# A change to a kernel

A Trainium2 kernel in raw Bass. Each change is traced through the code before it is run; then its result is given, and at the end why.

## The inputs

From the reference program:

~~~python
kernel_name = 'mk_adaln_d2_jaxref_r8_0a9a56'
~~~

The reference program's inputs, by name, type and shape:

~~~text
L0_attn_x: float32 [4, 512, 128]
L0_attn_Wqkv: float32 [384, 128]
L0_attn_Wout: float32 [128, 128]
L0_attn_bout: float32 [128]
L0_ffn_rms_w: float32 [128]
L0_ffn_gate_w: float32 [8, 128]
L0_ffn_W1: float32 [8, 128, 512]
L0_ffn_b1: float32 [8, 512]
L0_ffn_W2: float32 [8, 512, 128]
L0_ffn_b2: float32 [8, 128]
L0_c: float32 [4, 128]
L0_wmod: float32 [128, 768]
L1_attn_past_states: float32 [2, 1, 256, 128]
L1_attn_Wq: float32 [128, 128]
L1_attn_bq: float32 [128]
L1_attn_Wk: float32 [128, 128]
L1_attn_bk: float32 [128]
L1_attn_Wv: float32 [128, 128]
L1_attn_bv: float32 [128]
L1_attn_Wo: float32 [128, 128]
L1_attn_bo: float32 [128]
L1_attn_Wrq: float32 [128, 128]
L1_attn_brq: float32 [128]
L1_attn_Wrk: float32 [128, 128]
L1_attn_brk: float32 [128]
L1_attn_Wrv: float32 [128, 128]
L1_attn_brv: float32 [128]
L1_attn_Wg: float32 [256, 128]
L1_attn_bg: float32 [128]
L1_ffn_Wg: float32 [128, 8]
L1_ffn_W1: float32 [8, 128, 512]
L1_ffn_W3: float32 [8, 128, 512]
L1_ffn_W2: float32 [8, 512, 128]
L1_c: float32 [4, 128]
L1_wmod: float32 [128, 768]
~~~

## The kernel

This version passes the check below. Parts that the changes do not touch are left out, as marked.

~~~python
from contextlib import ExitStack
import concourse.bass as bass
from concourse import mybir
F32 = mybir.dt.float32
F32R = mybir.dt.float32r
BF16 = mybir.dt.bfloat16
I32 = mybir.dt.int32
U32 = mybir.dt.uint32
ALU = mybir.AluOpType
ACT = mybir.ActivationFunctionType
# ... lines 11 to 17 stand in the diff
BR = {"qkv": (0, 384), "o0": (384, 128), "o1": (512, 128), "rq": (640, 128), "rkv": (768, 256), "g": (1024, 128)}
# ... lines 19 to 26 stand in the diff
GROUP_OF = tuple(tuple(g for q in range(3) for g in range(len(GROUPS[l])) if q in GROUPS[l][g]) for l in range(2))
ROWS = tuple(tuple(sum(TILES_OF[q] for q in qs) for qs in GROUPS[l]) for l in range(2))
FULL = tuple((128 * 2 * sum(TILES_OF[:q + 1]) - 127 * E + 127) // 128 for q in range(2))
MOST = (128 * 2 * sum(TILES_OF) + 127 * E) // 128
OLD = (128 * 2 * sum(TILES_OF[:2]) + 127 * E) // 128 - FULL[1]
SLOTS = (tuple(n + E - 1 for n in ROWS[0]), (FULL[0], FULL[1] - FULL[0], MOST - FULL[1]))
OFF = (0, FULL[0], FULL[1])
PER, SPARE = 16, 24
# ... lines 35 to 40 left out
ROW = 132
ST_TAKES = ("mT",)
CLAMPED = "VectorE has bounded the numbers by the last expert or tile before it writes them"
LAG = 2
# ... lines 45 to 51 stand in the diff
ZERO_PARTS = [(0, g, j) for g in range(2) for j in range(0, SLOTS[0][g], 8)] + [(1, 0, E * PER + j) for j in range(0, SPARE, 8)]
L0_UNITS = [("L0", b, b, g) for b in range(NB) for g in range(4)]
L1_SEQ = [("self", 0), ("self", 1), ("rec", 0), ("self", 2), ("rec", 1), ("self", 3), ("rec", 2), ("rec", 3)]
L1_UNITS = [(kind, k, b, g) for k, (kind, b) in enumerate(L1_SEQ) for g in range(4)]
# ... lines 56 to 67 stand in the diff
def in_turn(*gens):
    for g in gens:
        yield from g
def slow(g):
    for _ in g:
# ... lines 73 to 91 left out
def xs_loads(l, c):
    return sum(chunk_tiles(1, k) if l else 1 for k in range(c % 4, c + 1, 4))
# ... lines 94 to 102 stand in the diff
    return next((m for m in range(n - 1, -1, -1) if weight_set(l, m) == weight_set(l, n)), None)
def v_at(g):
    return VG * g - 16 * (g % 2)
def plan():
    order, flags = [], set()
    def do(*phase):
        order.append(phase)
# ... lines 110 to 118 left out
    def prep_qkv(l, b, k):
        do("xh", l, b)
        yield from wait(2)
        do("hT", l, b)
        yield
# ... lines 124 to 130 stand in the diff
            for b in range(NB):
                do("scb", l, b)
# ... lines 133 to 147 left out
        for what in ("Va1", "Kbd2"):
# ... lines 149 to 158 left out
    def qprep(l, u, unit):
        do("ldq", l, u)
        yield
    def front(l, u, unit):
# ... lines 163 to 175 left out
        yield from wait(AFTER_MAX[l])
        do("mT", l, u)
        flags.add(("shifted", l, u))
# ... lines 179 to 185 stand in the diff
            if l == 0:
                for j in range(4):
# ... lines 188 to 212 left out
    def epi0(b):
        do("oT0", b)
        yield
        do("proj0", b)
        if b < 3:
            yield
# ... lines 219 to 234 stand in the diff
        do("gate", b)
        yield
        do("half", b)
# ... lines 238 to 245 left out
    def token_rows(l, b):
        gap = 1 if b == 3 else 2
        yield from ln_stats(f"rows{l}{b}", [b], gap)
        for part in ("rows", "rowsC", "rowsS"):
            do(part, l, b)
            if b < 3 or part == "rowsS":
                yield
        if l == 0:
            do("rms", b)
            yield
            do("rmsum", b)
            yield from wait(gap + 3 if b < 3 else gap)
            do("rmsrec", b)
        yield from wait(3)
        do("rowsT", l, b)
        yield from wait(2 if b < 3 else 1)
        do("logits", l, b)
        yield
    def route(l, q):
# ... lines 265 to 309 left out
        for ph in chain:
# ... lines 311 to 360 left out
        ns, tiles, chunks, where = SLOTS[l][0], TILES[l], CHUNKS[l], CHUNK_OF[l]
# ... lines 362 to 405 left out
    def leftovers():
        for q in (1, 2):
            for n in range(TILES_OF[q]):
                do("gather", 0, q, n)
                yield from wait(2)
        for b in (2, 3):
            yield from wait(6)
            yield from slow(combine(0, b))
        for t in range(4):
            yield
            do("clearRV", t)
            do("clearkst", t)
        do("past1")
    def prep_next():
        while ("sum", 0, 0) not in flags:
            yield
        yield from ln_stats("next", [0], 3)
        do("xh", 1, 0)
# ... lines 424 to 433 stand in the diff
    def past_prep():
        do("past0")
        yield
        do("pastT")
        yield
        for t in range(4):
            do("pastkv", t)
            yield
        do("past2")
    def past_keys():
        for g in range(4):
            do("pastK", g)
            yield from wait((6, 14, 4, 4)[g])
    def modulation(b):
        do("modsgn", 1, b)
        yield
# ... lines 450 to 455 stand in the diff
        hops = (wait(n) for n in HOPS)
        do("oTr", b, k)
        yield from next(hops)
# ... lines 459 to 505 left out
    def wiping():
        for k in range(E):
            do("wipe", k)
            yield from wait(16)
    def pipeline(l, units, prep, fast):
        starts = {}
# ... lines 512 to 518 stand in the diff
            starts.setdefault(step, []).append(slow(g))
        for step, g in fast:
            starts.setdefault(step, []).append(g)
        play(starts)
# ... lines 523 to 532 left out
    do("clear", "Kbd0")
    do("clear", "Kbd1")
# ... lines 535 to 548 stand in the diff
             + [(at["ln", b], ln_stats(f"b{b}", [b], 2)) for b in range(1, NB)] + [(6, constants())],
             [(0, clearing()), (at["route", 0], in_turn(token_rows(0, 0), token_rows(0, 1), route(0, 0))),
              (at["route", 1], in_turn(epi0(2), token_rows(0, 2), route(0, 1))), (at["first"], first_tokens(0)),
              (at["experts"], experts(0)),
# ... lines 553 to 569 stand in the diff
                                 (at["route", 1], in_turn(token_rows(1, 2), route(1, 1))),
# ... lines 571 to 579 stand in the diff
    return ph[0] in ST_TAKES
class Waits:
    def __init__(self, eng):
        self.eng, self.had = eng, {}
    def wait_ge(self, s, v):
        if v > self.had.get(s.name, 0):
            self.eng.wait_ge(s, v)
            self.had[s.name] = v
def program(nc, d):
    with ExitStack() as ctx:
        base = (nc.sbuf_base + 63) // 64 * 64
        top = [base]
        def sem(name):
            return ctx.enter_context(nc.semaphore(name))
        def at(name, shape, dt, off):
            return nc.alloc_sbuf_tensor_at(name, shape, dt, offset=off)
# ... lines 596 to 608 left out
        ident = sb("ident", [128, 128])
# ... lines 610 to 617 stand in the diff
        back8, marks16 = iotas[:, 0:E], iotas[:, 8:24]
        rowno = iotas[:, 64:88]
        mask_off = top[0]
# ... lines 621 to 625 left out
        wo = [sb("wo0", [128, 128])]
        wqkv1_off = top[0]
        wqkv.append(sb("wqkv1", [128, 384]))
        wo.append(sb("wo1", [128, 128]))
# ... lines 630 to 634 left out
        wrq = sb("wrq", [128, 128])
        wrkv = sb("wrkv", [128, 256])
        wg = sb("wg", [128, 2, 128])
# ... lines 638 to 652 left out
        RKT = at("RKT", [128, 4, 512], F32R, fw0)
        QK0 = top[0]
# ... lines 655 to 666 stand in the diff
        Et = [sb(f"Et{i}", [128, 2, 512]) for i in range(4)]
        rv0 = top[0]
# ... lines 669 to 673 left out
        hT = sb("hT", [128, 512])
# ... lines 675 to 682 left out
        oT = sb("oT", [128, 512])
        outs0 = top[0]
        outs = [sb(f"outs{i}", [128, 512]) for i in range(2)]
        kst = at("kst", [128, 4, 512], F32, outs0)
        outT0 = top[0]
        outT = [sb(f"outT{i}", [128, 512]) for i in range(2)]
# ... lines 689 to 704 left out
        ffns = []
# ... lines 706 to 804 left out
        Xd1 = nc.dram_tensor("Xd1", ((E * PER + SPARE) * 128, ROW), F32, kind="Internal").ap()
        Yd = [nc.dram_tensor(f"Yd0{g}", (SLOTS[0][g] * 128, D), F32, kind="Internal").ap() for g in range(2)]
        Dq = [nc.dram_tensor(f"Dq{i}", (H, 32, 512), F32, kind="Internal").ap() for i in range(2)]
        Dk = [nc.dram_tensor(f"Dk{i}", (H, 32, 512), F32, kind="Internal").ap() for i in range(2)]
# ... lines 809 to 813 left out
        units = [L0_UNITS, L1_UNITS]
        def number(*names):
            return {ph: n for n, ph in enumerate(ph for ph in order if ph[0] in names)}
        def before(ph, *names):
            return sum(p[0] in names for p in order[:spot_of[ph]])
# ... lines 819 to 835 left out
        n_split = number("split")
        n_ksplit = {ph: n for n, ph in enumerate(p for p in order if p[0] == "split" and (p[1] == 0 or L1_SEQ[p[3]][0] == "self"))}
# ... lines 838 to 840 left out
        L1_KEYS = [u for u, unit in enumerate(L1_UNITS) if unit[0] != "rec"]
        def earlier(ph, names, same):
            return next((p for p in order[:spot_of[ph]][::-1] if p[0] in names and same(p)), None)
# ... lines 844 to 856 stand in the diff
            return k_staged, 48 * (n_ksplit["split", l, (k, L1_SEQ[k][1])[l], k] + 1)
        def has_keys(l, k):
            return l == 0 or L1_SEQ[k][0] == "self"
# ... lines 860 to 871 stand in the diff
        def filled(ph):
            return n_misc[ph] + 1
        def taken(ph):
            return (dve_took, n_dve[ph] + 1) if by_vector(ph) else (act_took, n_act[ph] + 1)
# ... lines 876 to 887 stand in the diff
        q_high, k_high, q_low, k_low = sem("q_high"), sem("k_high"), sem("q_low"), sem("k_low")
        xs_in = [[sem(f"xs_in{l}{i}") for i in range(4)] for l in range(2)]
        y_stored = [[sem(f"y_stored{l}{i}") for i in range(4)] for l in range(2)]
        scattered = [[sem(f"scattered{l}{g}") for g in range(len(SLOTS[l]))] for l in range(2)]
        gathered = [[sem(f"gathered{l}{b}") for b in range(NB)] for l in range(2)]
        out_stored = sem("out_stored")
        misc_full, act_took, dve_took = sem("misc_full"), sem("act_took"), sem("dve_took")
        mx_full, mx_red = sem("mx_full"), sem("mx_red")
        st_full, exp_done = sem("st_full"), sem("exp_done")
        pv_half, pvs_done = sem("pv_half"), sem("pvs_done")
        hid1_full, hid3_full, y_full = sem("hid1_full"), sem("hid3_full"), sem("y_full")
        silu_done, h_done, y_out = sem("silu_done"), sem("h_done"), sem("y_out")
# ... lines 900 to 903 left out
        norm_done, res_done, comb_done = sem("norm_done"), sem("res_done"), sem("comb_done")
# ... lines 905 to 908 left out
        dve_step, pool_step = sem("dve_step"), sem("pool_step")
        rows_set, squares_done = sem("rows_set"), sem("squares_done")
        z_mc, z_v, z_kbd, z_ones, z_zero = sem("z_mc"), sem("z_v"), sem("z_kbd"), sem("z_ones"), sem("z_zero")
# ... lines 912 to 948 left out
        L0_TILES = len(TILES[0])
# ... lines 950 to 954 left out
        def _(e):
            sp = Waits(e)
            def load(key, out, src):
                e.dma_start(out, src).then_inc(ld[key], 16)
            for ph in order:
                what, a = ph[0], ph[1:]
                if what == "begin":
                    load("x0", x[:, 0:4, :], d["x"][0].rearrange("(t p) n -> p t n", p=128))
                    load("id", ident[:, :], d["ident"])
                    load("brow", brf[:, :], d["brow"])
                    load("cols2", cols2[:, :], d["cols2"])
                    for i in range(2):
# ... lines 967 to 995 stand in the diff
                    n = q_no(l, u)
                    sp.wait_ge(ld[f"rows{k % 2}"], 32)
                    sp.wait_ge(*q_stored(l, k))
                    if n >= NQ:
                        l_, u_ = (0, n - NQ) if n - NQ < 16 else (1, n - NQ - 16)
                        sp.wait_ge(st_full, n_st["st", l_, u_, 3, 3] + 1)
                    if l and 0 < u < NQ:
                        sp.wait_ge(y_full, before(("between",), "output"))
                        sp.wait_ge(comb_done, before(("between",), "combine"))
# ... lines 1005 to 1008 left out
                elif what == "ldk":
                    l, u = a
                    kind, k, b, g = units[l][u]
                    slot = n_ksplit["split", l, b, k] % 2
                    sp.wait_ge(ld[f"rows{slot}"], 32)
                    sp.wait_ge(*k_stored(l, k))
                    if l == 0:
                        if u >= 3:
                            sp.wait_ge(st_full, n_st["st", 0, u - 3, 3, 3] + 1)
                        else:
                            sp.wait_ge(z_kbd, u + 1)
                        for j in range(4):
                            e.dma_start(Kbd[u % 3][32 * j:32 * j + 32, j, :].bitcast(F32), Dk[slot][4 * g + j, :, :]
# ... lines 1022 to 1037 stand in the diff
                    e.dma_start(xh[:, :].rearrange("p (s n) -> p s n", s=4),
                                d["past"].rearrange("q o (c p) n -> p (q o c) n", p=128)).then_inc(ld["past"], 16)
                elif what == "loadx":
# ... lines 1041 to 1043 left out
                    for part in range(g + 1) if l else (g,):
                        sp.wait_ge(scattered[l][part], 16 * ROWS[l][part] * (l + 1))
# ... lines 1046 to 1056 left out
                    _, ids = nc.values_load_multi_w_load_instructions(
                        ffns[1].ids[0:1, OFF[g] + j:OFF[g] + j + m], engines=[mybir.EngineType.SP], min_val=0,
                        max_val=E * PER + SPARE - 1)
                    for t in range(m):
                        rows = Xd1.rearrange("(s p) n -> p s n", p=128)[:, bass.ds(ids[t], 1), :]
# ... lines 1062 to 1082 left out
            def settle(ins):
                nonlocal steps
                ins.then_inc(pool_step, 1)
                steps += 1
                pool.wait_ge(pool_step, steps)
# ... lines 1088 to 1257 left out
        def _(e):
# ... lines 1259 to 1264 left out
            def load(key, out, src):
                e.dma_start(out, src).then_inc(ld[key], 16)
            def evict(ph, out, func=ACT.Copy, **kw):
                act.wait_ge(misc_full, filled(ph))
                e.activation(out, bank(ph)[:, :], func, **kw).then_inc(act_took, 1)
            for ph in order:
                what, a = ph[0], ph[1:]
# ... lines 1272 to 1277 stand in the diff
                    act.wait_ge(ld["wqkv0"], 16)
                    load("mask", maskw[:, :], d["mask"])
                    load("wm0r", wmod[0][:, 256:768], d["wmod0"][:, 256:768])
# ... lines 1281 to 1296 left out
                elif what == "zeros":
# ... lines 1298 to 1300 left out
                    wide = (D, ROW)[l]
                    e.dma_start((Xd1 if l else Xd0[g]).rearrange("(s p) n -> p s n", p=128)[:, j:j + m, :],
                                zero[:, 0:wide].unsqueeze(1).broadcast_to([128, m, wide])).then_inc(zeroed[l], 16)
                elif what == "wipe":
                    k, = a
                    blank, rows = 128 * E * PER, 128 * PER
# ... lines 1307 to 1321 left out
                elif what == "w1":
                    act.wait_ge(pv_half, 2 * before(ph, "pv"))
                    act.wait_ge(misc_full, before(ph, *MISC))
                    act.wait_ge(comb_done, before(ph, "combine"))
# ... lines 1326 to 1336 stand in the diff
                    if n:
                        act.wait_ge(q_staged, 48 * n)
                    if l == 0:
                        evict(ph, Xq[:, :])
                    else:
                        act.wait_ge(ld["bcol"], 16)
# ... lines 1343 to 1367 left out
                elif what == "mT":
                    l, u = a
                    rows = 64 if units[l][u][0] == "rec" else 32
# ... lines 1371 to 1376 left out
                elif what == "st":
                    l, u, c, j = a
                    s = n_st[ph]
                    q0 = 128 * c if l == 0 else 0
# ... lines 1381 to 1383 left out
                    e.activation(Et[s // 2 % 4][:, j % 2, q0:512], bank(ph)[:, q0:512], ACT.Exp,
                                 scale=SCALE).then_inc(exp_done, 1)
# ... lines 1386 to 1399 left out
                elif what == "outs":
                    b, = a
                    if b >= 2:
                        act.wait_ge(blend_done, n_blend["blend", b - 2, L1_SEQ.index(("rec", b - 2))] + 1)
                    else:
                        act.wait_ge(misc_full, filled(("pastK", 3)))
                    evict(ph, outs[b % 2][:, :])
                elif what == "outT":
# ... lines 1408 to 1414 stand in the diff
                    l, b = a
                    gone = oT_let_go(ph)
                    if gone is not None:
                        act.wait_ge(gone[0], gone[1])
                    if l == 0:
                        act.wait_ge(ld["rms"], 16)
# ... lines 1421 to 1508 left out
        def _(e):
# ... lines 1510 to 1518 left out
            def turn(src, n=4):
                for t in range(n):
                    ins = nc.tensor.transpose(bank(ph)[:, t * 128:(t + 1) * 128], src(t), ident[:, :])
                ins.then_inc(misc_full, 1)
# ... lines 1523 to 1538 left out
            for ph in order:
# ... lines 1540 to 1546 left out
                if what == "modcol":
                    l, = a
                    pe.wait_ge(sc_done, 1)
                    pe.wait_ge(ld[f"wm{l}"], 16)
                    for i in range(2):
                        ins = nc.tensor.matmul(bank(ph)[:, 4 * i:4 * i + 4], wmod[l][:, i * 128:(i + 1) * 128],
                                               sc[:, 4 * l:4 * l + 4], start=True, stop=True)
# ... lines 1554 to 1559 stand in the diff
                    l, b = a
                    pe.wait_ge(scb_done, n_scb["scb", l, b] + 1)
                    pe.wait_ge(ld[("wm0r", "wm1")[l]], 16)
                    nc.tensor.matmul(bank(ph)[:, :], scb[:, 4 * l + b, :], wmod[l][:, 256:768],
                                     start=True, stop=True).then_inc(misc_full, 1)
                elif what == "hT":
                    l, b = a
# ... lines 1567 to 1572 stand in the diff
                    pe.wait_ge(ld[f"wqkv{l}"], 16)
                    n0 = 0 if what == "pq" else 128
                    nc.tensor.matmul(bank(ph)[:, :], wqkv[l][:, n0:n0 + 128], hT[:, :], start=True, stop=True).then_inc(misc_full, 1)
# ... lines 1576 to 1587 left out
                elif what == "mT":
                    l, u = a
                    pe.wait_ge(mcol_done, n_mcol["mcol", l, u] + 1)
                    nc.tensor.transpose(bank(ph)[:, 0:128], Mc[l][u % 2][:, :], ident[:, :]).then_inc(misc_full, 1)
                elif what == "mx":
                    l, u, t, j = a
                    kind, k, b, g = units[l][u]
                    n = 128 * (t + 1) if l == 0 else 512
                    r = slice(32 * j, 32 * j + 32) if l else slice(0, 128)
                    pe.wait_ge(*q_ready(l, u))
                    if kind == "rec":
# ... lines 1599 to 1605 stand in the diff
                elif what == "st":
                    l, u, c, j = a
# ... lines 1608 to 1614 stand in the diff
                elif what in ("pva", "pv"):
                    l, u, c = a
                    kind, k, b, g = units[l][u]
                    rec = kind == "rec"
                    cols = slice(128 * c, 512) if l == 0 else slice(0, 256) if what == "pva" else slice(256, 512)
                    first, done = c == 0 and (rec or g % 2 == 0), c == 3 and (rec or g % 2 == 1)
                    if first:
                        pe.wait_ge(pvs_done, before(ph, "fin"))
# ... lines 1623 to 1651 left out
                elif what == "proj0":
                    pe.wait_ge(*taken(("oT0", a[0])))
                    pe.wait_ge(ld["wo0"], 16)
                    project([oT], [wo[0][:, :]], "o0")
                elif what == "outs":
                    b, = a
                    pe.wait_ge(*taken(("oT1", b, L1_SEQ.index(("self", b)))))
                    pe.wait_ge(ld["wo1"], 16)
# ... lines 1660 to 1667 stand in the diff
                    pe.wait_ge(ld["wrq"], 16)
                    nc.tensor.matmul(bank(ph)[:, :], wrq[:, :], outT[b % 2][:, :], start=True, stop=True).then_inc(misc_full, 1)
                elif what == "gate":
                    b, = a
                    pe.wait_ge(*taken(("oTr", b, L1_SEQ.index(("rec", b)))))
                    pe.wait_ge(ld["wg"], 16)
# ... lines 1674 to 1769 left out
        def _(e):
# ... lines 1771 to 1773 left out
            def step(ins):
                nonlocal steps
                ins.then_inc(dve_step, 1)
                steps += 1
            def settle():
                dve.wait_ge(dve_step, steps)
# ... lines 1780 to 1787 left out
            def high(dst, src):
                return e.tensor_scalar(dst.bitcast(I32), src.bitcast(I32), HI, None, ALU.bitwise_and)
# ... lines 1790 to 1796 left out
            for ph in order:
# ... lines 1798 to 1872 left out
                elif what == "hT" and by_vector(ph):
                    l, b = a
                    hT_free(ph)
                    dve.wait_ge(modcol_done, l + 1)
# ... lines 1877 to 1882 stand in the diff
                    dve.wait_ge(*taken(("pq", l, b, k) if has_keys(l, k) else ("rq", b, k)))
                    if n:
                        dve.wait_ge(q_staged, 48 * n)
                        high(hq[:, :], Xq[:, :]).then_inc(q_high, 1)
                    else:
                        high(hq[:, :], Xq[:, :]).then_inc(q_high, 1)
                        dve.wait_ge(q_high, 1)
                        e.tensor_tensor(Xq[:, :], Xq[:, :], hq[:, :], ALU.subtract).then_inc(q_low, 1)
# ... lines 1891 to 1900 left out
                elif what == "mx":
                    l, u, t, j = a
                    kind, k, b, g = units[l][u]
# ... lines 1904 to 2074 left out
                        e.tensor_tensor(r["both"][:, :, :], r["hot0"][:, :, :], r["hot1"][:, :, :], ALU.add).then_inc(hot_done, 1)
# ... lines 2076 to 2087 left out
                    e.tensor_copy(r["rank"][:, :, :], bank(ph)[:, 0:8 * nt].rearrange("p (n e) -> p n e", e=E)).then_inc(dve_took, 1)
# ... lines 2089 to 2100 left out
                    step(e.tensor_tensor(r["rank"][:, :, :], r["rank"][:, :, :], r["carry"][:, :, 0:nt].rearrange("p e n -> p n e"), ALU.add))
# ... lines 2102 to 2399 left out
def kernel(**inputs):
# ... lines 2401 to 2409 left out
    arrays = {
# ... lines 2411 to 2417 left out
        "iotas": np.tile(np.concatenate([8 - np.arange(8), 128 * np.arange(16), np.arange(40), 128 * np.arange(24) + 1]).astype(np.float32), (128, 1))
        + (np.arange(88)[None, :] >= 64).astype(np.float32) * q[:, None].astype(np.float32),
# ... lines 2420 to 2426 stand in the diff
        "b2": np.tile(a["L0_ffn_b2"].reshape(1, -1), (128, 1)),
        "wqkv0": a["L0_attn_Wqkv"].T,
# ... lines 2429 to 2439 left out
        "gatew1": a["L1_ffn_Wg"],
        "L1W1": a["L1_ffn_W1"],
# ... lines 2442 to 2447 stand in the diff
        host["in_" + name] = np.ascontiguousarray(v)
        aps[name] = nc.dram_tensor("in_" + name, v.shape, mybir.dt.from_np(v.dtype), kind="ExternalInput").ap()
# ... lines 2450 to 2453 left out
~~~

## The check

Each version is built for the chip and then run in the instruction-level simulator with its race detector on. The run must end, and the outputs must be finite and agree with the reference within bounds. A version can fail by a data race, a semaphore race, a deadlock, NaN or inf, wrong values, a read of memory that it has not written, or a refusal by the build. The simulator fills memory that was never written with NaN and refuses most reads of bytes that still belong to an earlier tile.

## Change 1, to the kernel above

~~~diff
--- before.py
+++ after.py
@@ -11,7 +11,7 @@
 AX = mybir.AxisListType
 NB, NT, D, H, DH = 4, 16, 128, 16, 8
 F, E = 512, 8
-NQ = 4
+NQ, NK = 4, 4
 SCALE = DH ** -0.5
 HI = -4096
 VG, VW = 144, 576
@@ -19,8 +19,8 @@
 NBR = 1152
 NW, LEAD = 5, 3
 NRING, NST = 4, 3
-KPREP, QPREP, FRONT, BACK = (3, 4), 0, (10, 12), (34, 36)
-AFTER_MAX, FINISH = (2, 3), (2, 5)
+KPREP, QPREP, FRONT, BACK = (3, 1), (0, 2), (10, 12), (35, 40)
+AFTER_MAX, FINISH = (2, 2), (2, 3)
 PARTS = ((0, 1), (2,), (3,))
 TILES_OF = tuple(4 * len(bs) for bs in PARTS)
 GROUPS = (((0,), (1, 2)), ((0,), (1,), (2,)))
@@ -45,7 +45,7 @@
 HOPS = (1, 1, 0, 2, 0, 0, 1, 3, 0, 0, 1, 1, 1, 0)
 SENDS = (1, 1, 1)
 LAST_USE = (15, 27)
-WARM = (8, 6, 3, 24)
+WARM = (8, 6, 3, 12, 14)
 EARLY = tuple(range(1, NW))
 AHEAD = ()
 NA, NF = len(AHEAD), 4
@@ -56,12 +56,12 @@
 TILES = [[(g, j) for g in range(len(SLOTS[l])) for j in range(SLOTS[l][g])] for l in range(2)]
 CHUNKS = [[(g, j) for g in range(len(SLOTS[l])) for j in range(0, SLOTS[l][g], 4)] for l in range(2)]
 CHUNK_OF = [{(g, j): (CHUNKS[l].index((g, j // 4 * 4)), j % 4) for g, j in TILES[l]} for l in range(2)]
-STEPS0 = {("qkv", 1): 40, ("qkv", 2): 104, ("qkv", 3): 168, ("epi", 0): 106, ("epi", 1): 170, ("ln", 1): 16, ("ln", 2): 72,
+STEPS0 = {("qkv", 1): 34, ("qkv", 2): 98, ("qkv", 3): 162, ("epi", 0): 106, ("epi", 1): 170, ("ln", 1): 16, ("ln", 2): 72,
           ("ln", 3): 136, ("route", 0): 186, ("route", 1): 234, ("route", 2): 296, "first": 240, "experts": 295, "next": 296}
-STEPS1 = {("self", 1): 41, ("rec", 0): 111, ("self", 2): 169, ("rec", 1): 239, ("self", 3): 297, ("rec", 2): 367, ("rec", 3): 431,
+STEPS1 = {("self", 1): 35, ("rec", 0): 112, ("self", 2): 163, ("rec", 1): 239, ("self", 3): 291, ("rec", 2): 367, ("rec", 3): 434,
           ("blend", 0): 263, ("blend", 1): 391, ("blend", 2): 503, ("rows", 0): 331, ("route", 0): 406, ("route", 1): 522,
-          ("route", 2): 556, "weights": 424, "past": 59, ("ln", 1): 22, ("ln", 2): 148, ("ln", 3): 276, ("mod", 0): 100,
-          ("mod", 1): 124, ("mod", 2): 148, ("mod", 3): 172, "wipe": 60, "keys": 92, "first": 480, "experts": 550}
+          ("route", 2): 560, "weights": 430, "weights2": 250, "past": 59, ("ln", 1): 22, ("ln", 2): 148, ("ln", 3): 276, ("mod", 0): 100,
+          ("mod", 1): 124, ("mod", 2): 148, ("mod", 3): 172, "wipe": 60, "keys": 84, "first": 480, "experts": 554}
 def wait(n):
     for _ in range(n):
         yield
@@ -94,9 +94,7 @@
 def ones_ahead(ph):
     if ph[0] != "mx" or ph[1] == 0:
         return 0
-    if ph[2] < 2:
-        return 2 if ph[4] % 2 == 0 else 0
-    return 0
+    return (3, 1)[ph[2]] if ph[2] < 2 and ph[4] % 2 == 0 else 0
 def weight_set(l, n):
     return n % NW if l == 0 or n < NF else (0, 1, 4, 2, 3)[(n - NF) % NW]
 def had_set(l, n):
@@ -124,7 +122,11 @@
         for what in ("pq", "pk", "vp", "split"):
             do(what, l, b, k)
             yield
-        do("stage", l, b, k)
+        yield from stage(l, b, k)
+    def stage(l, b, k):
+        for piece in range(6 if l == 0 or L1_SEQ[k][0] == "self" else 3):
+            do("stage", l, b, k, piece)
+            yield
     def constants():
         yield from wait(6)
         for l in range(2):
@@ -179,7 +181,7 @@
         yield
         do("mput", l, u)
     def normal(l, u):
-        yield from wait(FINISH[l] if (l, u) != (1, 31) else 0)
+        yield from wait(FINISH[l] if (l, u) not in ((0, 15), (1, 31)) else 0)
         do("norm", l, u)
     def back(l, u, unit, starts, at):
         for c in range(4):
@@ -219,16 +221,17 @@
         do("add0", b)
     def epi_self(b, k, k2):
         do("oT1", b, k)
+        yield from wait(3)
+        do("outT", b)
+        yield from wait(3)
+        do("rq", b, k2)
         yield from wait(2)
+        do("split", 1, b, k2)
+        yield from wait(2)
+        for _ in stage(1, b, k2):
+            yield from wait(2)
         do("outs", b)
-        yield from wait(2)
-        do("outT", b)
-        yield from wait(2)
-        do("rq", b, k2)
         yield
-        do("split", 1, b, k2)
-        yield
-        do("stage", 1, b, k2)
     def epi_rec(b, k):
         do("oTr", b, k)
         yield
@@ -424,10 +427,12 @@
         yield from wait(2)
         do("hT", 1, 0)
         yield
-        for what in ("pq", "pk", "vp", "split"):
+        for what in ("pq", "pk", "split"):
             do(what, 1, 0, 0)
             yield
-        do("stage", 1, 0, 0)
+        do("vp", 1, 0, 0)
+        for _ in stage(1, 0, 0):
+            pass
         yield
         do("ldq", 1, 0)
         do("ldk", 1, 0)
@@ -450,6 +455,9 @@
         do("modabs", 1, b)
     def layer1_weights():
         do("w1")
+        yield
+    def layer1_weights2():
+        do("w1b")
         yield
     def last_batch():
         b, k, q, tag = 3, 7, 2, "rows13"
@@ -512,7 +520,7 @@
         for u, unit in enumerate(units):
             if u:
                 starts.setdefault(16 * u + KPREP[l], []).append(kprep(l, u, unit))
-                starts.setdefault(16 * u + QPREP, []).append(qprep(l, u, unit))
+                starts.setdefault(16 * u + QPREP[l], []).append(qprep(l, u, unit))
             starts.setdefault(16 * u + FRONT[l], []).append(front(l, u, unit))
             starts.setdefault(16 * u + BACK[l], []).append(back(l, u, unit, starts, 16 * u + BACK[l]))
         for step, g in prep:
@@ -535,14 +543,17 @@
     do("hT", 0, 0)
     do("warm", 2)
     do("brow", 1)
-    for what in ("pq", "pk", "vp", "split"):
+    do("k0")
+    do("q0")
+    for what in ("pq", "pk", "vp"):
         do(what, 0, 0, 0)
     do("warm", 3)
-    do("stage", 0, 0, 0)
+    do("k0put")
+    do("split", 0, 0, 0)
+    for _ in stage(0, 0, 0):
+        pass
     do("brow", 2)
     do("brow", 3)
-    do("ldq", 0, 0)
-    do("ldk", 0, 0)
     at = STEPS0
     pipeline(0, L0_UNITS, [(at["qkv", b], prep_qkv(0, b, b)) for b in range(1, NB)]
              + [(at["epi", b], epi0(b)) for b in range(2)]
@@ -553,17 +564,18 @@
               (at["route", 2], in_turn(epi0(3), token_rows(0, 3), route(0, 2))),
               (at["next"], prep_next())])
     do("between")
+    do("warm", 4)
     where = {s: k for k, s in enumerate(L1_SEQ)}
-    at, prep = STEPS1, []
+    at, prep, fast = STEPS1, [], []
     for k, (kind, b) in enumerate(L1_SEQ):
         if k:
-            prep.append((at[kind, b], epi_self(b, where["self", b], k) if kind == "rec" else prep_qkv(1, b, k)))
+            (fast if kind == "rec" else prep).append((at[kind, b], epi_self(b, where["self", b], k) if kind == "rec" else prep_qkv(1, b, k)))
         if kind == "rec" and b < 2:
             prep.append((at["blend", b], epi_rec(b, k)))
-    prep += [(at["rows", 0], token_rows(1, 0)), (at["weights"], layer1_weights()), (at["past"], past_prep())]
+    prep += [(at["rows", 0], token_rows(1, 0)), (at["weights"], layer1_weights()), (at["weights2"], layer1_weights2()), (at["past"], past_prep())]
     prep += [(at["ln", b], ln_stats(f"late{b}", [b], 3)) for b in range(1, NB)]
     prep += [(at["mod", b], modulation(b)) for b in range(NB)]
-    pipeline(1, L1_UNITS, prep, [(4, leftovers()), (at["wipe"], wiping()), (at["keys"], past_keys()),
+    pipeline(1, L1_UNITS, prep, fast + [(4, leftovers()), (at["wipe"], wiping()), (at["keys"], past_keys()),
                                  (at["route", 0], in_turn(slow(token_rows(1, 1)), route(1, 0))),
                                  (at["first"], first_tokens(1)), *((k, ahead(n)) for n, k in enumerate(AHEAD)),
                                  (at["blend", 2], slow(epi_rec(2, 6))),
@@ -571,9 +583,9 @@
                                  (at["experts"], experts(1)), (at["route", 2], last_batch())])
     do("end")
     return order
-MISC = {"modcol", "modrow", "hT", "pq", "pk", "vp", "mT", "norm", "oT0", "proj0", "oT1", "outs", "outT", "rq", "oTr",
+MISC = {"modcol", "modrow", "hT", "k0", "q0", "pq", "pk", "vp", "mT", "norm", "oT0", "proj0", "oT1", "outs", "outT", "rq", "oTr",
         "gate", "rowsT", "logits", "rank", "getx", "pastT", "pastkv", "pastK"}
-VECTOR_TAKES = {"modcol", "norm", "proj0", "logits", "rank", "pastkv"}
+VECTOR_TAKES = {"modcol", "k0", "q0", "norm", "proj0", "logits", "rank", "pastkv"}
 def by_vector(ph):
     return ph[0] in VECTOR_TAKES or ph == ("hT", 0, 0)
 def beside_st(ph):
@@ -610,8 +622,8 @@
         tri = sb("tri", [128, 128])
         joined = {n: at(f"joined{n}", [128, E, n + 1], F32, top[0] + 32 * 5 * (n // 8)) for n in (4, 8)}
         top[0] += 512
-        rmsh = at("rmsh", [128, 5], F32, top[0] + 32)
-        rmsw, half, bcol = rmsh[:, 0:1], rmsh[:, 1:2], rmsh[:, 2:5]
+        rmsh = at("rmsh", [128, 6], F32, top[0] + 32)
+        rmsw, half, bcol = rmsh[:, 0:1], rmsh[:, 1:2], rmsh[:, 2:6]
         cols2 = sb("cols2", [2, 2])
         onesM = sb("onesM", [128, 128])
         iotas = sb("iotas", [128, 88])
@@ -655,12 +667,15 @@
         qk1 = QK0 + 16640
         va0 = top[0] = qk1 + 16640
         Xq, hq, Xk, hk = (at(name, [128, 512], F32, QK0 + 2048 * i) for i, name in enumerate(("Xq", "hq", "Xk", "hk")))
+        u0 = at("u0", [128, 264], F32, QK0 + 10240)
+        U0k, U0q, T0 = (at(name, [128, 512], F32, qk1 + 2048 * i) for i, name in enumerate(("U0k", "U0q", "T0")))
+        K0 = at("K0", [128, 512], F32R, qk1 + 6144)
         Mc = [[at(f"Mc{l}{i}", [128, 128], F32, (QK0 + 8192, qk1)[l] + 512 * i) for i in range(2)] for l in range(2)]
         Ms = [[at(f"Ms{l}{i}", [64, 128], F32, (QK0 + 8192, qk1)[l] + 1024 + 512 * i) for i in range(2)] for l in range(2)]
         Va = [sb(f"Va{i}", [128, 4, VW]) for i in range(2)]
         kbd0 = top[0]
         Kbd = [sb(f"Kbd{i}", [128, 4, 512], F32R) for i in range(3)]
-        KT = [at(f"KT{i}", [128, 512], F32R, kbd0 + 2048 * i) for i in range(3)]
+        KT = [at(f"KT{i}", [128, 512], F32R, kbd0 + 2048 * i) for i in range(NK)]
         modB = [[sb(f"modB0{b}", [128, 512]) for b in range(NB)], modB1]
         qa0 = top[0]
         Qs = [sb(f"Qs{i}", [128, 512], F32R) for i in range(NQ)]
@@ -844,13 +859,15 @@
         def q_no(l, u):
             return 16 * l + u
         def q_ready(l, u):
-            return q_in[q_no(l, u) % NQ], 16 * (q_no(l, u) // NQ + 1)
+            n = q_no(l, u)
+            return (q_in[n % NQ], 16 * (n // NQ + (n % NQ > 0))) if n else taken(("q0",))
         def m_ready(l, u):
-            return m_in[u % 2], 64 * (q_no(l, u) // 2 + 1)
+            return m_in[u % 2], sum(64 if units[k][v][0] == "rec" else 32 for k in range(l + 1)
+                                    for v in range(u % 2, u + 1 if k == l else 16, 2))
         def k_ready(l, u):
             if l == 0:
-                return kbd_in[u % 3], 64 * (u // 3 + 1)
-            return kt_in[u % 3], 16 * sum(v <= u and v % 3 == u % 3 for v in L1_KEYS)
+                return (kbd_in[u % 3], 64 * (u // 3 + (u % 3 > 0))) if u else (k0_put, 4)
+            return kt_in[u % NK], 16 * sum(v <= u and v % NK == u % NK for v in L1_KEYS)
         def q_stored(l, k):
             return q_staged, 48 * (n_split["split", l, (k, L1_SEQ[k][1])[l], k] + 1)
         def k_stored(l, k):
@@ -860,12 +877,12 @@
         def mc_cols(l, u, M_):
             kind = units[l][u][0]
             if kind == "rec":
-                both = M_[:, 0:64].rearrange("p (j past two t) -> p t j past two", j=4, past=2, two=2)
+                both = M_[:, 0:64].rearrange("p (past two j t) -> p t j past two", j=4, past=2, two=2)
                 return both[:, :, :, :, 0], both[:, :, :, :, 1]
-            both = M_[:, 0:32].rearrange("p (j two t) -> p t j two", j=4, two=2)
+            both = M_[:, 0:32].rearrange("p (two j t) -> p t j two", j=4, two=2)
             return both[:, :, :, 0], both[:, :, :, 1]
         def keys_let_go(u):
-            had = [v for v in L1_KEYS if v < u and v % 3 == u % 3]
+            had = [v for v in L1_KEYS if v < u and v % NK == u % NK]
             return st_full, n_st[("st", 1, had[-1], 3, 3) if had else ("st", 0, 15, 3, 3)] + 1
         def last_max(l, u):
             return n_mx["mx", l, u, 3, (3, 1)[l]] + 1
@@ -876,12 +893,13 @@
         def bank(ph):
             return st[n_bank[ph] % NST] if ph in n_bank else ring[n_ring[ph] % NRING]
         names = ("c", "wm0", "wm0r", "wm1", "x0", "x1", "x2", "x3", "id", "mask", "wqkv0", "wo0", "brow", "cols2", "tri", "iotas",
-                 "rows0", "rows1", "bcol", "gw0", "rms", "wqkv1", "wo1", "wrq", "wrkv", "gw1", "wg", "w1", "w2", "b2", "l1w1", "l1w3", "l1w2",
+                 "rows0", "rows1", "bcol", "u0", "gw0", "rms", "wqkv1", "wo1", "wrq", "wrkv", "gw1", "wg", "w1", "w2", "b2", "l1w1", "l1w3", "l1w2",
                  "past")
         ld = {k: sem("ld_" + k) for k in names}
         zeroed, wiped = [sem(f"zeroed{l}") for l in range(2)], sem("wiped")
         kbd_in = [sem(f"kbd_in{i}") for i in range(3)]
-        kt_in = [sem(f"kt_in{i}") for i in range(3)]
+        kt_in = [sem(f"kt_in{i}") for i in range(NK)]
+        u0_in, k0_put = sem("u0_in"), sem("k0_put")
         q_in = [sem(f"q_in{i}") for i in range(NQ)]
         m_in = [sem(f"m_in{i}") for i in range(2)]
         q_staged, k_staged = sem("q_staged"), sem("k_staged")
@@ -967,29 +985,26 @@
                         for n, rows in enumerate((Dq, Dk)):
                             load(f"rows{i}", rows[i][:, 24:32, :], d["rows8"][n])
                 elif what == "stage":
-                    l, b, k = a
-                    n, slot = n_split["split", l, b, k], k % 2
-                    if n >= 2:
-                        for i in range(NQ):
-                            sp.wait_ge(q_in[i], 16 * (n - 1))
-                    sp.wait_ge(q_high, n + 1)
-                    for piece in (0, 2):
-                        e.dma_start(Dq[slot][:, 8 * piece:8 * piece + 8, :], hq[:, :]).then_inc(q_staged, 16)
-                    sp.wait_ge(q_low, n + 1)
-                    e.dma_start(Dq[slot][:, 8:16, :], Xq[:, :]).then_inc(q_staged, 16)
-                    if has_keys(l, k):
-                        n = n_ksplit["split", l, b, k]
-                        slot = n % 2
-                        if n >= 2:
-                            m = n - 2
-                            l_, k_ = next(p[1::2] for p in n_ksplit if n_ksplit[p] == m)
-                            for g in range(4):
-                                sp.wait_ge(*k_ready(l_, 4 * k_ + g))
+                    l, b, k, piece = a
+                    sp_ = ("split", l, b, k)
+                    of = n_split if piece < 3 else n_ksplit
+                    n = of[sp_]
+                    if n >= 2 and piece % 3 == 0:
+                        had = next(p for p in of if of[p] == n - 2)
+                        for g in range(4):
+                            sp.wait_ge(*(q_ready if piece < 3 else k_ready)(had[1], 4 * had[3] + g))
+                    if piece in (0, 1):
+                        sp.wait_ge(q_high, n + 1)
+                        e.dma_start(Dq[k % 2][:, 16 * piece:16 * piece + 8, :], hq[:, :]).then_inc(q_staged, 16)
+                    elif piece == 2:
+                        sp.wait_ge(q_low, n + 1)
+                        e.dma_start(Dq[k % 2][:, 8:16, :], Xq[:, :]).then_inc(q_staged, 16)
+                    elif piece in (3, 4):
                         sp.wait_ge(k_high, n + 1)
-                        for piece in (0, 1):
-                            e.dma_start(Dk[slot][:, 8 * piece:8 * piece + 8, :], hk[:, :]).then_inc(k_staged, 16)
+                        e.dma_start(Dk[n % 2][:, 8 * piece - 24:8 * piece - 16, :], hk[:, :]).then_inc(k_staged, 16)
+                    else:
                         sp.wait_ge(k_low, n + 1)
-                        e.dma_start(Dk[slot][:, 16:24, :], Xk[:, :]).then_inc(k_staged, 16)
+                        e.dma_start(Dk[n % 2][:, 16:24, :], Xk[:, :]).then_inc(k_staged, 16)
                 elif what == "ldq":
                     l, u = a
                     kind, k, b, g = units[l][u]
@@ -1022,16 +1037,15 @@
                                         ).then_inc(kbd_in[u % 3], 16)
                     else:
                         sp.wait_ge(*keys_let_go(u))
-                        e.dma_start(KT[u % 3][:, :].bitcast(F32), Dk[slot][4 * g:4 * g + 4, :, :].rearrange("j r n -> (j r) n")
-                                    ).then_inc(kt_in[u % 3], 16)
+                        e.dma_start(KT[u % NK][:, :].bitcast(F32), Dk[slot][4 * g:4 * g + 4, :, :].rearrange("j r n -> (j r) n")
+                                    ).then_inc(kt_in[u % NK], 16)
                 elif what == "mput":
                     l, u = a
                     wide = 4 if units[l][u][0] == "rec" else 2
                     q = Qs[q_no(l, u) % NQ]
                     sp.wait_ge(*taken(("mT", l, u)))
-                    for j in range(4):
-                        e.dma_start(q[32 * j + 24:32 * j + 24 + wide, :].bitcast(F32),
-                                    Ms[l][u % 2][4 * wide * j:4 * wide * j + 4 * wide, :]).then_inc(m_in[u % 2], 16)
+                    for m in range(wide):
+                        e.dma_start(q[24 + m:128:32, :].bitcast(F32), Ms[l][u % 2][16 * m:16 * m + 16, :]).then_inc(m_in[u % 2], 16)
                 elif what == "past0":
                     p = earlier(ph, ("hT",), lambda p: True)
                     sp.wait_ge(misc_full, filled(p))
@@ -1272,6 +1286,7 @@
                 if what == "begin":
                     e.dma_start(cT[:, :], d["cT"]).then_inc(ld["c"], 16)
                     e.dma_start(wmod[0][:, 0:256], d["wmod0"][:, 0:256]).then_inc(ld["wm0"], 16)
+                    load("u0", u0[:, :], d["u0"])
                     e.dma_start(wqkv[0][:, :], d["wqkv0"]).then_inc(ld["wqkv0"], 16)
                     act.wait_ge(ld["c"], 16)
                     e.activation(sc[:, :], cT[:, :], ACT.Silu).then_inc(sc_done, 1)
@@ -1326,11 +1341,27 @@
                     B = ffns[1]
                     load("l1w1", B.W1[:, :, :], d["L1W1"].rearrange("e p f -> p e f"))
                     load("l1w3", B.W3[:, :, :], d["L1W3"].rearrange("e p f -> p e f"))
+                elif what == "w1b":
+                    act.wait_ge(misc_full, before(ph, *MISC))
+                    act.wait_ge(comb_done, before(ph, "combine"))
+                    B = ffns[1]
                     load("l1w2", B.W2[:, :, :, :].rearrange("p e c n -> p (e c) n"),
                          d["L1W2"].rearrange("e (c p) n -> p (e c) n", p=128))
                 elif what == "modrow":
                     l, b = a
                     evict(ph, modB[l][b][:, :])
+                elif what == "k0":
+                    act.wait_ge(misc_full, filled(ph))
+                    e.activation(U0k[:, :], bank(ph)[:, :], ACT.Identity, scale=u0[:, 259:260], bias=u0[:, 260:261]).then_inc(u0_in, 1)
+                elif what == "q0":
+                    act.wait_ge(misc_full, filled(ph))
+                    e.activation(U0q[:, :], bank(ph)[:, :], ACT.Copy, scale=u0[:, 257:258]).then_inc(u0_in, 1)
+                elif what == "k0put":
+                    act.wait_ge(z_kbd, 1)
+                    act.wait_ge(*taken(("k0",)))
+                    for j in range(2):
+                        s = slice(32 * j, 32 * j + 32)
+                        e.activation(Kbd[0][s, j, :], K0[s, :], ACT.Copy).then_inc(k0_put, 1)
                 elif what in ("pq", "rq"):
                     l, b, k = a if what == "pq" else (1, *a)
                     n = n_split["split", l, b, k]
@@ -1408,7 +1439,10 @@
                     b, = a
                     if b >= 2:
                         act.wait_ge(misc_full, filled(("gate", b - 2)))
-                    evict(ph, outT[b % 2][:, :])
+                    else:
+                        act.wait_ge(misc_full, filled(("pastK", 3)))
+                    act.wait_ge(ld["bcol"], 16)
+                    evict(ph, outT[b % 2][:, :], ACT.Identity, bias=bcol[:, 3:4])
                 elif what == "gate":
                     evict(ph, oT[:, :], ACT.Tanh, scale=0.5)
                 elif what == "rowsT":
@@ -1554,6 +1588,8 @@
                     ins.then_inc(misc_full, 1)
                 elif what == "warm":
                     pe.wait_ge(z_ones, 1)
+                    if a[0] == 4:
+                        pe.wait_ge(h_done, L0_TILES)
                     for _ in range(WARM[a[0]]):
                         nc.tensor.matmul(pv[:, 0:128], onesM[:, :], onesM[:, :], start=True, stop=True)
                 elif what == "modrow":
@@ -1567,6 +1603,11 @@
                     pe.wait_ge(ld["id"], 16)
                     pe.wait_ge(xh_done, n_xh["xh", l, b] + 1)
                     turn(lambda t: xh[:, t * 128:(t + 1) * 128])
+                elif what in ("k0", "q0"):
+                    pe.wait_ge(*taken(("hT", 0, 0)))
+                    pe.wait_ge(ld["u0"], 16)
+                    n0 = 128 if what == "k0" else 0
+                    nc.tensor.matmul(bank(ph)[:, :], u0[:, n0:n0 + 128], hT[:, :], start=True, stop=True).then_inc(misc_full, 1)
                 elif what in ("pq", "pk"):
                     l, b, k = a
                     pe.wait_ge(*taken(("hT", l, b)))
@@ -1599,7 +1640,7 @@
                         keys = RKT[r, g, :]
                         pe.wait_ge(*taken(("pastK", g)))
                     else:
-                        keys = KT[u % 3][r, :] if l else Kbd[u % 3][r, j, :]
+                        keys = KT[u % NK][r, :] if l else Kbd[u % 3][r, j, :]
                         pe.wait_ge(*k_ready(l, u))
                     nc.tensor.matmul(bank(ph)[:, 0:n], Qs[q_no(l, u) % NQ][r, t * 128:(t + 1) * 128], keys[:, 0:n],
                                      start=True, stop=True).then_inc(mx_full, 1)
@@ -1608,7 +1649,7 @@
                     kind, k, b, g = units[l][u]
                     q0 = 128 * c if l == 0 else 0
                     r = slice(32 * j, 32 * j + 32) if l else slice(0, 128)
-                    keys = RKT[r, g, :] if kind == "rec" else KT[u % 3][r, :] if l else Kbd[u % 3][:, j, :]
+                    keys = RKT[r, g, :] if kind == "rec" else KT[u % NK][r, :] if l else Kbd[u % 3][:, j, :]
                     pe.wait_ge(*m_ready(l, u))
                     nc.tensor.matmul(bank(ph)[:, q0:512], keys[:, c * 128:(c + 1) * 128], Qs[q_no(l, u) % NQ][r, q0:512],
                                      start=True, stop=True).then_inc(st_full, 1)
@@ -1660,8 +1701,9 @@
                     project([oT], [wo[1][:, :]], "o1")
                 elif what == "outT":
                     b, = a
-                    pe.wait_ge(*taken(("outs", b)))
-                    turn(lambda t: outs[b % 2][:, t * 128:(t + 1) * 128])
+                    pe.wait_ge(*taken(("oT1", b, L1_SEQ.index(("self", b)))))
+                    pe.wait_ge(ld["wo1"], 16)
+                    nc.tensor.matmul(bank(ph)[:, :], wo[1][:, :], oT[:, :], start=True, stop=True).then_inc(misc_full, 1)
                 elif what == "rq":
                     b, k2 = a
                     pe.wait_ge(*taken(("outT", b)))
@@ -1877,6 +1919,23 @@
                     dve.wait_ge(misc_full, filled(ph))
                     e.tensor_scalar(hT[:, :], bank(ph)[:, :], modT[l][:, 1, b:b + 1], modT[l][:, 0, b:b + 1],
                                     ALU.mult, ALU.add).then_inc(dve_took, 1)
+                elif what in ("k0", "q0"):
+                    dve.wait_ge(misc_full, filled(ph))
+                    settle()
+                    step(high(T0[:, :], bank(ph)[:, :]))
+                    settle()
+                    dve.wait_ge(u0_in, 1 if what == "k0" else 2)
+                    if what == "k0":
+                        e.scalar_tensor_tensor(K0[:, :], T0[:, :], u0[:, 258:259], U0k[:, :], ALU.mult, ALU.add).then_inc(dve_took, 1)
+                        dve.wait_ge(*taken(ph))
+                    else:
+                        e.scalar_tensor_tensor(Qs[0][:, :], T0[:, :], u0[:, 256:257], U0q[:, :], ALU.mult, ALU.add).then_inc(dve_took, 1)
+                        dve.wait_ge(*taken(ph))
+                elif what == "k0put":
+                    dve.wait_ge(z_kbd, 1)
+                    for j in range(2, 4):
+                        s = slice(32 * j, 32 * j + 32)
+                        e.tensor_copy(Kbd[0][s, j, :], K0[s, :]).then_inc(k0_put, 1)
                 elif what == "split":
                     l, b, k = a
                     n = n_split[ph]
@@ -2420,7 +2479,7 @@
         "cols2": np.eye(2, dtype=np.float32),
         "rows8": np.stack([np.zeros((16, 8, 512), np.float32),
                            np.tile(np.where(np.arange(8) < 2, -1.0, 0.0).astype(np.float32)[None, :, None], (16, 1, 512))]),
-        "bcol": np.stack([a["L1_attn_bq"], a["L1_attn_bk"], a["L1_attn_brq"]], axis=1),
+        "bcol": np.stack([a["L1_attn_bq"], a["L1_attn_bk"], a["L1_attn_brq"], a["L1_attn_bo"]], axis=1),
         "brow": np.tile(np.concatenate([a["L1_attn_bq"], a["L1_attn_bk"], a["L1_attn_bv"], a["L0_attn_bout"],
                                         a["L1_attn_bo"], a["L1_attn_brq"], a["L1_attn_brk"], a["L1_attn_brv"],
                                         a["L1_attn_bg"]]), (2, 1)),
@@ -2442,6 +2501,15 @@
         "L1W3": a["L1_ffn_W3"],
         "L1W2": a["L1_ffn_W2"],
     }
+    rows = np.arange(128) % 32
+    kind = np.where(rows < 24, rows // 8, 3)
+    wide = 8 * (np.arange(128) // 32) + rows % 8
+    used = (kind < 3).astype(np.float32)
+    def signs(low):
+        return [np.where(kind == 3, 0.0, np.where(kind == low, -1.0, 1.0)), (kind == low).astype(np.float64)]
+    wt = a["L0_attn_Wqkv"].T
+    arrays["u0"] = np.concatenate([wt[:, wide] * used, wt[:, 128 + wide] * used] + [c[:, None] for c in (
+        *signs(1), *signs(2), np.where((rows == 24) | (rows == 25), -1.0, 0.0), *[np.zeros(128)] * 3)], axis=1).astype(np.float32)
     nc = bacc.Bacc("TRN2", target_bir_lowering=False, num_devices=1)
     host, aps = {}, {}
     for name, v in arrays.items():
~~~

### Trace

1. Diff in order.
   - Constants: `NK = 4`, new `KPREP/QPREP/BACK/FINISH`, a fifth `WARM` entry, shifted `STEPS0/STEPS1`, and `ones_ahead` counts 3 and 1.
   - `stage` is split into pieces (6 with keys, 3 for rec). `epi_self` is reordered to outT, rq, split, stage, outs.
   - `prep_next` moves `vp` after `split`. `w1` is split and gains `w1b`.
   - Prologue: phases `k0`, `q0`, `k0put` replace `ldq/ldk(0,0)`. `warm 4` follows `between`.
   - Buffers: `rmsh` 6 wide, `u0`, `U0k`, `U0q`, `T0`, `K0`, and a fourth `KT`.
   - Semaphores: `u0_in`, `k0_put`, `ld_u0`, `kt_in[3]`. Targets of `q_ready`, `m_ready`, `k_ready` change.
   - `mput` uses strided rows and the `mc_cols` layout is permuted. `outT` becomes a direct matmul with bias. Host array `u0` is added.

2. Addresses. `Mc[0]`/`Ms[0]` end at QK0+8192+1024+1024 = QK0+10240, where `u0` starts; it needs 1056 bytes, so it ends at QK0+11296, below 16640. `U0k`, `U0q`, `T0`, `K0` fill qk1..qk1+8192. The printed tenants there are `Mc[1]`/`Ms[1]`, which belong to layer 1. `rmsh` now ends at 32+24 = 56 bytes past top; `cols2` starts at the same top, and allocations appear rounded to 64, so `onesM` should begin at 64. The allocator body is left out.

3. Does the prologue compute the same Q and K? Dq rows 0-7 and 16-23 were `hq`, rows 8-15 the low part. `signs(1)` gives T0 factor -1 and raw factor 1 for kind 1, so x-high; otherwise the result is high. K uses `signs(2)`, low at rows 16-23, matching piece 5. Rows 24 and 25 of K get -1 through column 260, as `rows8[1]` did; Q gets 0. Column `8*(p//32)+p%8` is head j of group 0. Widths: 128+128+2+2+1+3 = 264. The values match.

4. Is every prologue read ordered? PE waits `ld["u0"]` and `taken(("hT",0,0))`; ACT and DVE follow through `misc_full`. DVE waits `u0_in` 1 for k0 and 2 for q0 before its final op, so `dve_took` also covers ACT's read of the bank, and the ring reuse is guarded. `T0` is rewritten only after `dve.wait_ge(*taken(ph))` of k0. `K0` reaches ACT through `taken(("k0",))` and DVE through its own wait.

5. Bank sharing: ACT's Identity and DVE's `high` both read `bank(ph)` after the same `misc_full` value, with no order between them. The Trainium skill's PSUM page says two engines reading one bank and quadrant together raise PSUM_COLLISION on silicon. The accesses are both reads, so no bytes conflict. Whether the simulator reports a read-read overlap is not shown. The passing kernel's `pv_half`, with separate `pva` and `pv` halves, hints at one bank being shared by columns, but its reader is left out. This remains an open risk.

6. `Kbd[0]` for unit 0: ACT writes blocks 0 and 1, DVE blocks 2 and 3, all after `z_kbd` >= 1, with four increments. PE waits `(k0_put, 4)`, which only the full set meets. Off-block zeros come through the same wait. Operands start at partitions 0, 32, 64 and 96, equal on input and output.

7. Load counts. `q_in[0]`: n=4 expects 16*(1+0)=16, its first load; n=16 expects 64 after loads 4, 8, 12, 16. Slot 1, n=1 expects 16. `kbd_in[0]`: u=3 expects 64; `kbd_in[1]`: u=1 expects 64, u=4 expects 128. Layer 1 `kt_in[u % NK]` counts its own loads. `KT[3]` covers kbd0+6144..8192, inside `Kbd[0]`, last used by unit 15; `keys_let_go(3)` waits `("st",0,15,3,3)`.

8. `mput`: column index is now 16m+4j+t. Slice `24+m:128:32` has rows j=0..3 of 512, filled from 16 rows of 128 taken in order 4j+t, so the layouts agree; m = 2*past+two, as before. The stride is on the leading partition dimension of a DMA. Increments are 32 for plain units and 64 for rec. `m_ready(0,2)` = 64; `m_ready(1,0)` = 8*32+32 = 288. The reuse wait for `Ms` is left out; if it goes through `m_ready`, it agrees.

9. Could the pieces come after the loads on the SP queue? The body of `slow` is partly left out. Taking two steps per yield, layer 0 `qkv 1` starts at 34, pieces fall at offsets 7..12 doubled, and the last is near 34+24=58, before ldq at 64 and ldk at 67. Layer 1: 35+24=59 against 65. Rec is now in `fast`: 112+10, +12, +14 = 126, before ldq at 130; the last is 434+14=448 against 450. No reversal appears at that rate.

10. Staging reuse: for n=2 it waits `q_ready(0,0..3)` and `k_ready(0,0..3)`, whose loads were issued by about step 51, long before 98+14. For the last rec (k=7), had is k=5, units 20..23, ldq by 370. Three 16s per split keep the 48 target, and ldq of split n waits for it before stage n+1 is issued.

11. `outT`: `wo[1]` as lhsT with `oT` as rhs gives the transposed projection; `bcol[:,3:4]` is `L1_attn_bo`, guarded by `ld["bcol"]`. `kst` at `outs0` spans 8192 bytes, so it covers both `outT` buffers. Does the earlier write hit live keys? The new `else` waits `filled(("pastK",3))`, emitted at 84+6+14+4=108, before `outT` at 115; no cycle. `outs` at 128 is now the last reader of `oT`, and the next `oT` writer is at step 263 or later.

12. `warm 4` writes pv after `h_done` = L0_TILES, which covers readers of the hidden values. The layer-0 attention readers of pv precede the norms that PE already consumed. Where y lives is left out.

13. `w1b` drops the `pv_half` wait and loads W2 near step 250 instead of 424. Which bytes W2 covers is left out, so no fault can be drawn from it; it keeps the `misc_full` and `comb_done` waits.

14. Schedule sums: unit 31 back begins at 496+40=536, and `last_batch` moves by 4 to 560, as `BACK` moved by 4. `oT1` at 112 follows unit 3's norm, at 111.

15. No certain fault is found. The riskiest accesses are the two-engine read of the k0/q0 bank, whose reuse is closed by `dve.wait_ge(u0_in, ...)` before `dve_took`, and the early W2 load, whose bytes are not printed. The forecast is a pass.

Verdict before the run: it passes the check (chance of passing: 72 in 100).

### Result

The version failed with a data race.

~~~text
PsumBankConflict: PSUM bank conflict (core 0): DVE READ(ring2) and the earlier Activation READ(ring2) both use PSUM bank 3, partitions 0-31, and nothing orders them: the earlier instruction is Activation instruction #17 and engine DVE is only synchronized with Activation instructions through #5.
Prior Instruction I-2519 : ACT Activation wait:S[misc_full]>=3 out=[dt.float32@U0k_94_set:[[512, 128], [1, 512]]] in=[dt.float32@ring2_set:[[512, 128], [1, 512]], dt.float32@u0_93_set+260:[[264, 128], [1, 1]], dt.float32@u0_93_set+259:[[264, 128], [1, 1]], 0] func=ActivationFunctionType.Identity  update:S[u0_in]++1
Current Instruction I-11978 : DVE TensorScalarPtr wait:S[dve_step]>=3 out=[dt.int32@T0_96_set:[[512, 128], [1, 512]]] in=[dt.int32@ring2_set:[[512, 128], [1, 512]], -4096] op0=AluOpType.bitwise_and reverse0=False op1=AluOpType.bypass reverse1=False apply_transpose=False is_tensor_scalar_addr=False is_scalar_tensor_tensor=False is_tensor_tensor_scan=False negate_second_output=False  update:S[dve_step]++1
~~~

## Trying a fix

Step 5 found it. ACT's `U0k` activation (#17, waiting `misc_full` >= 3) and DVE's `high` into `T0` (waiting `dve_step` >= 3) read `ring2`, bank 3, while `u0_in` is awaited only after `high`. That wait must precede the read; q0 shares the line.

~~~diff
--- before.py
+++ after.py
@@ -1923,7 +1923,7 @@
                     dve.wait_ge(misc_full, filled(ph))
                     settle()
+                    dve.wait_ge(u0_in, 1 if what == "k0" else 2)
                     step(high(T0[:, :], bank(ph)[:, :]))
                     settle()
-                    dve.wait_ge(u0_in, 1 if what == "k0" else 2)
                     if what == "k0":
                         e.scalar_tensor_tensor(K0[:, :], T0[:, :], u0[:, 258:259], U0k[:, :], ALU.mult, ALU.add).then_inc(dve_took, 1)
~~~

ACT increments `u0_in` when its bank read completes, so counts 1 and 2 order the `high` of k0 and of q0 behind it. ACT needs only `misc_full` there, and VectorE already waited on the same counts in the same phase, so no new cycle arises. `dve_took` still covers both readers. The remaining risk is a fault this early stop hid: `warm` 4 on `pv`, the earlier W2 load, or the staging counts. Chance of passing: 72 in 100.

The patched version passed the check.

The run confirms that waiting on `u0_in` before `high` clears the reported pair and that no second fault stops the check; the patched version was not run on a chip. The patch cures the fault and gives up only the overlap of the two engines' reads, which the bank does not allow. The same line orders `q0`, which no run tested alone.

## Why change 1 failed

Two engines on one PSUM bank and quadrant must be ordered, reads included; the message enforces this and the Trainium skill's PSUM page gives the ground. `taken(ph)` names a single taker for a phase's bank, ACT or DVE; `k0` and `q0` are listed for VectorE, yet ACT reads their banks too. The older `split` phase has DVE read `Xq` in SBUF after ACT's eviction.

A chip would be harmed if the reads overlap: that page reports ScalarE-read with VectorE-read raising `PSUM_COLLISION` and mostly returning wrong data.

The trace in hindsight. Step 5 found the exact pair, "after the same `misc_full` value, with no order between them", and cited the PSUM page, then left it as an open risk. It reasoned that both are reads, so "no bytes conflict", and leaned on `pv_half`, whose reader it could not see. What went unweighed was that the hazard is the bank, not the bytes: the page says colliding reads return wrong data.

Step 15 still listed that read as risky, but set against it only that `dve.wait_ge(u0_in, ...)` before `dve_took` closes the bank's reuse, and forecast a pass. That line guards the read of `U0k` and the later reuse of the bank, as step 4 says, but it stood after `high`. The order of the two lines in the printed hunk was enough to decide the case before the run.

Step 11 holds a slip that did not cause the failure: the next `oT` writer is `oT1` of batch 1, at `("rec", 1): 239`, not at step 263 or later. It still comes after `outs` at 128, and the patched version passed with that schedule.

To carry over. When a change makes two different engines access the same quadrant of one PSUM bank, reads included, check that something orders the later access after the earlier one has completed; a wait before some later instruction, or the fact that both only read, does not order them.
